# A change to a kernel

A Trainium2 kernel in raw Bass. Each change is traced through the code before it is run; then its result is given, and at the end why.

## The inputs

From the reference program:

~~~python
kernel_name = 'mk_conv_preact_d1_conv_nchw384_f7a290'
_drawn_inputs = setup_inputs
def setup_inputs(seed: int = 0):
    np.random.seed(seed)
    _w = jnp.asarray
    def _rec_inputs():
        import jax
        import jax.numpy as jnp
        _gk = jax.random.key(seed)
        x = 7.572e-06 + 1 * jax.random.normal(jax.random.fold_in(_gk, 1), (32, 384, 28, 28), jnp.float32)
        return x
    x = _rec_inputs()
    def _L0_conv_setup():
        import jax, jax.numpy as jnp
        import numpy as np
        B, C, H, W = (32, 384, 28, 28)
        E, HID, K = (4, 384, 2)
        key = jax.random.key(seed)
        ks = jax.random.split(key, 5)
        x = jax.random.normal(ks[0], (B, C, H, W), jnp.float32)
        gate_w = jax.random.normal(ks[1], (C, E), jnp.float32) * 0.02
        gate_b = jnp.zeros((E,), jnp.float32)
        w1 = jax.random.normal(ks[2], (E, HID, C), jnp.float32) * 0.02
        b1 = jnp.zeros((E, HID), jnp.float32)
        w2 = jax.random.normal(ks[3], (E, C, HID), jnp.float32) * 0.02
        b2 = jnp.zeros((E, C), jnp.float32)
        return {'x': x, 'gate_w': gate_w, 'gate_b': gate_b, 'w1': w1, 'b1': b1, 'w2': w2, 'b2': b2}
    _L0_conv_all = _L0_conv_setup()
    _L0_conv_in = {k: v for k, v in _L0_conv_all.items() if k in ('gate_w', 'gate_b', 'w1', 'b1', 'w2', 'b2', )}
    del _L0_conv_all
    return {
        "x": x,
        "L0_conv_gate_w": _L0_conv_in["gate_w"],
        "L0_conv_gate_b": _L0_conv_in["gate_b"],
        "L0_conv_w1": _L0_conv_in["w1"],
        "L0_conv_b1": _L0_conv_in["b1"],
        "L0_conv_w2": _L0_conv_in["w2"],
        "L0_conv_b2": _L0_conv_in["b2"],
    }
def setup_inputs(seed=0):
    import zlib
    import numpy as np
    out = dict(_drawn_inputs(seed))
    spreads = {'L0_conv_gate_b': (0.0, 0.1), 'L0_conv_b1': (0.0, 0.1), 'L0_conv_b2': (0.0, 0.1)}
    factors = {}
    for name, (base, spread) in spreads.items():
        noise = np.random.default_rng([zlib.crc32(name.encode()), seed]).standard_normal(out[name].shape)
        drawn = base * np.exp(spread * noise) if base else spread * noise
        out[name] = jnp.asarray(drawn.astype(out[name].dtype))
    for name, factor in factors.items():
        out[name] = (out[name] * factor).astype(out[name].dtype)
    return out
~~~

## The kernel

This version passes the check below. Parts that the changes do not touch are left out, as marked.

~~~python
import concourse.bass as bass
from concourse import mybir
from contextlib import ExitStack
B, C, PIX = 32, 384, 784
E, HID = 4, 384
P = 128
NJ = C // P
NK = HID // P
HALVES = 2
HALF = PIX // HALVES
T = 512
TILES = B * PIX // T
SLOTS = 3
GROUPS_PER_32 = 8
GN_EPS = 1e-5
QUART = PIX // 4
GJ = -(-QUART // 32)
ROWS = E + 1
UNITS = TILES * E
CHUNKS = UNITS * NK
TILE_CHUNKS = E * NK
ZB = 4
RING = 2 * NK
HIDS = 3
EARLY = 5
WARM = 9
SCAN_LINKS = 35
LEAD = 26
def pieces(t):
    parts, at = [], T * t
    while at < T * (t + 1):
        b, lo = divmod(at, PIX)
        n = min(PIX - lo, T * (t + 1) - at)
        parts.append((b, lo, n, at - T * t))
        at += n
    return parts
PIECES = [len(pieces(t)) for t in range(TILES)]
def parts_to(t):
    return sum(PIECES[:t + 1])
def slot_parts(t):
    return sum(PIECES[t % 2:t + 1:2])
def first_tile(n):
    return n * PIX // T
def last_tile(n):
    return ((n + 1) * PIX - 1) // T
def conv_moe(nc, x, gate_w, gate_b, w1, b1, w2, b2, out):
    f32, f32r, i32 = mybir.dt.float32, mybir.dt.float32r, mybir.dt.int32
    ALU, ACT, AX = mybir.AluOpType, mybir.ActivationFunctionType, mybir.AxisListType
# ... lines 49 to 51 left out
    with ctx:
        def sb(name, shape, dt=f32):
            return ctx.enter_context(nc.sbuf_tensor(name, shape, dt))
        def pb(name, shape):
            return ctx.enter_context(nc.psum_tensor(name, shape, f32))
        def sem(name):
            return ctx.enter_context(nc.semaphore(name))
# ... lines 59 to 67 left out
        gw_pad = sb("gw_pad", [P, NJ, 32])
        gb = sb("gb", [P, E])
# ... lines 70 to 75 left out
        w_in = sb("w_in", [P, 3, NJ * HID])
        slab = NJ * HID
        def slab_of(tile, i):
            return tile[:, i * slab:(i + 1) * slab]
# ... lines 80 to 82 left out
        w1_in = [slab_of(rows_flat, 0), slab_of(rows_flat, 1), slab_of(res_flat, 0), w_in[:, 0]]
        w2_in = [res_flat[:, NJ * T:NJ * T + slab], slab_of(hid_flat, 0), w_in[:, 1], w_in[:, 2]]
        early = rows[:, 1, 0:EARLY]
        st6 = sb("st6", [P, NJ * HALVES, 6])
        st = sb("st", [P, 2, 32])
        stT = sb("stT", [P, 2, GROUPS_PER_32, 4])
        pad = sb("pad", [1, 1])
# ... lines 90 to 98 left out
        norm = sb("norm", [P, 2, 32])
        lg_rows = sb("lg_rows", [P, GJ * 32])
        lg_pix = sb("lg_pix", [P, GJ, 32])
        lg = sb("lg", [P, GJ, E])
        lg_max = sb("lg_max", [P, GJ])
        ex = sb("ex", [P, GJ, E])
        ssum = sb("ssum", [P, GJ])
        score = sb("score", [P, GJ, E])
        pair_hi = sb("pair_hi", [P, GJ, 2])
        pair_lo = sb("pair_lo", [P, GJ, 2])
        top1 = sb("top1", [P, GJ])
        top2 = sb("top2", [P, GJ])
        mid = sb("mid", [P, 2, GJ])
        gap = sb("gap", [P, GJ])
        zexp = sb("zexp", [P, GJ])
        den = sb("den", [P, GJ])
        w_second = sb("w_second", [P, GJ])
        wpix = sb("wpix", [P, GJ, 32])
        wrow = sb("wrow", [P, GJ * 32])
        wtmp = sb("wtmp", [P, GJ, E])
        order = sb("order", [P, GJ, E])
        pick = sb("pick", [P, GJ, E])
        pick_max = sb("pick_max", [P, GJ])
        onehot = sb("onehot", [P, 2, GJ, E])
        rest = sb("rest", [P, GJ, E])
# ... lines 124 to 126 left out
        present = sb("present", [P, 2 * E])
# ... lines 128 to 133 left out
        g_ps = pb("g_ps", [P, 512])
        rows_dram = nc.dram_tensor("rows_dram", (32, B * PIX), f32).ap()
# ... lines 136 to 157 left out
        wrow_ready = sem("wrow_ready")
        rows_written = sem("rows_written")
# ... lines 160 to 162 left out
        gap_ready = sem("gap_ready")
        gexp_ready = sem("gexp_ready")
# ... lines 165 to 172 left out
                self.gate_ready = sem(pre + "gate_ready")
                self.gate_copied = sem(pre + "gate_copied")
                self.logit_ready = sem(pre + "logit_ready")
                self.exp_ready = sem(pre + "exp_ready")
                self.cnt_ready = sem(pre + "cnt_ready")
                self.cnt_summed = sem(pre + "cnt_summed")
        main = Sems("")
        scan = Sems("scan_")
        scan_step = sem("scan_step")
        scan_free = sem("scan_free")
        def half(h):
            return slice(h * HALF, (h + 1) * HALF)
        def load_x(sp, s, b, q, h):
            sp.dma_start(x_raw[:, q, :, half(h)], x_v[b][:, :, half(h)]).then_inc(s.x_loaded[q][h], 16)
        class Links:
            def __init__(self, eng, s, base):
                self.eng, self.s, self.base, self.n = eng, s, base, 0
            def inc(self, ins):
                self.n += 1
                ins.then_inc(self.s, 1)
            def wait(self):
                self.eng.wait_ge(self.s, self.base + self.n)
            def link(self, ins):
                self.inc(ins)
                self.wait()
        def stats(dve, s, loads, q, h, lk):
            dve.wait_ge(s.x_loaded[q][h], loads * 16)
            for j in range(NJ):
                ins = nc.vector.bn_stats(st6[:, HALVES * j + h], x_raw[:, q, j, half(h)])
            lk.inc(ins)
        def group_stats(dve, s, n, lk):
            lk.wait()
            nc.vector.memset(pad[:, :], 0.0)
            lk.link(nc.vector.bn_aggr(st[:, :, 0], st6[:, :, :].rearrange("p a b -> p (a b)")))
            lk.link(nc.vector.transpose(stT[:, :, :, :].rearrange("p a g f -> p (a g f)"),
                                        st[:, :, :].rearrange("p a b -> p (a b)")))
            lk.link(nc.vector.tensor_reduce(gsum[:, :], stT[:, 0], AX.X, ALU.add))
            lk.link(nc.vector.tensor_scalar(gmean[:, :], gsum[:, :], 0.25, None, ALU.mult))
            lk.link(nc.vector.tensor_tensor(dev[:, :, :], stT[:, 0],
                                            gmean[:, :].unsqueeze(2).to_broadcast([P, GROUPS_PER_32, 4]),
                                            ALU.subtract))
            lk.link(nc.vector.tensor_tensor(dev2[:, :, :], dev[:, :, :], dev[:, :, :], ALU.mult))
            lk.link(nc.vector.tensor_tensor(dev[:, :, :], dev2[:, :, :], stT[:, 1], ALU.add))
            lk.link(nc.vector.tensor_reduce(gvar[:, :], dev[:, :, :], AX.X, ALU.add))
            nc.vector.tensor_scalar(gvar_eps[:, :], gvar[:, :], 0.25, GN_EPS, ALU.mult,
                                    ALU.add).then_inc(s.var_ready, 1)
# ... lines 219 to 221 left out
        def norm_columns(dve, s, n, lk):
            lk.inc(nc.vector.tensor_copy(back[:, 0], gmean[:, :].unsqueeze(2).to_broadcast([P, GROUPS_PER_32, 4])))
            dve.wait_ge(s.rstd_ready, n + 1)
            lk.link(nc.vector.tensor_copy(back[:, 1], rstd[:, :].unsqueeze(2).to_broadcast([P, GROUPS_PER_32, 4])))
            lk.link(nc.vector.transpose(norm[:, :, :].rearrange("p a b -> p (a b)"),
                                        back[:, :, :, :].rearrange("p a g f -> p (a g f)")))
        def normalise(dve, s, n, q, lo, hi):
            xs = x_raw[:, q, :, lo:hi]
            nc.vector.tensor_scalar(xs, xs, norm[:, 0, 0:1], norm[:, 1, 0:1],
                                    ALU.subtract, ALU.mult).then_inc(s.xn_ready, 1)
        def split_x_hi(act, t, i):
            b, lo, n, at = pieces(t)[i]
            act.wait_ge(main.xn_ready, HALVES * b + (1 if lo + n <= HALF or t == 0 else 2))
            if t >= 2:
                act.wait_ge(z_ready, TILE_CHUNKS * (t - 1))
            nc.scalar.copy(x_hi[:, t % 2, :, at:at + n], x_raw[:, b % SLOTS, :, lo:lo + n]).then_inc(
                main.xhi_ready, 1)
        def split_x_lo(dve, t, i):
            b, lo, n, at = pieces(t)[i]
            dve.wait_ge(main.xhi_ready, parts_to(t - 1) + i + 1)
            nc.vector.tensor_tensor(x_lo[:, t % 2, :, at:at + n], x_raw[:, b % SLOTS, :, lo:lo + n],
                                    x_hi[:, t % 2, :, at:at + n].bitcast(f32), ALU.subtract).then_inc(
                main.xlo_ready, 1)
        def gate_product(pe, s, n, q):
            pe.wait_ge(s.xn_ready, HALVES * (n + 1))
            for j in range(NJ):
                for g in range(4):
                    ins = nc.tensor.matmul(g_ps[32 * g:32 * (g + 1), 0:QUART], gw_pad[:, j],
                                           x_raw[:, q, j, g * QUART:(g + 1) * QUART],
                                           start=(j == 0), stop=(j == NJ - 1), tile_position=(0, 32 * g))
            ins.then_inc(s.gate_ready, 1)
        def gate_copy(act, s, n):
            act.wait_ge(s.gate_ready, n + 1)
            nc.scalar.copy(lg_rows[:, 0:QUART], g_ps[:, 0:QUART]).then_inc(s.gate_copied, 1)
        def over_experts(ap):
            return ap.unsqueeze(2).to_broadcast([P, GJ, E])
        def over_pixels(ap):
            return ap.unsqueeze(1).to_broadcast([P, GJ, E])
        def gate_logits(dve, s, n, lk):
            dve.wait_ge(s.gate_copied, n + 1)
            lk.link(nc.vector.transpose(lg_pix[:, :, :].rearrange("p c r -> p (c r)"), lg_rows[:, :]))
            lk.link(nc.vector.tensor_tensor(lg[:, :, :], lg_pix[:, :, 0:E], over_pixels(gb[:, :]), ALU.add))
            lk.link(nc.vector.tensor_reduce(lg_max[:, :], lg[:, :, :], AX.X, ALU.max))
            nc.vector.tensor_tensor(lg[:, :, :], lg[:, :, :], over_experts(lg_max[:, :]),
                                    ALU.subtract).then_inc(s.logit_ready, 1)
        def gate_exp(act, s, n):
            act.wait_ge(s.logit_ready, n + 1)
            nc.scalar.activation(ex[:, :, :], lg[:, :, :], ACT.Exp).then_inc(s.exp_ready, 1)
        def gate_top2(dve, s, n, lk):
            dve.wait_ge(s.exp_ready, n + 1)
            lk.link(nc.vector.tensor_reduce(ssum[:, :], ex[:, :, :], AX.X, ALU.add))
            lk.link(nc.vector.reciprocal(lg_max[:, :], ssum[:, :]))
            lk.link(nc.vector.tensor_tensor(score[:, :, :], ex[:, :, :], over_experts(lg_max[:, :]), ALU.mult))
            lk.inc(nc.vector.tensor_tensor(pair_hi[:, :, :], score[:, :, 0:2], score[:, :, 2:4], ALU.max))
            lk.link(nc.vector.tensor_tensor(pair_lo[:, :, :], score[:, :, 0:2], score[:, :, 2:4], ALU.min))
            lk.inc(nc.vector.tensor_tensor(top1[:, :], pair_hi[:, :, 0], pair_hi[:, :, 1], ALU.max))
            lk.inc(nc.vector.tensor_tensor(mid[:, 0], pair_hi[:, :, 0], pair_hi[:, :, 1], ALU.min))
            lk.link(nc.vector.tensor_tensor(mid[:, 1], pair_lo[:, :, 0], pair_lo[:, :, 1], ALU.max))
            lk.link(nc.vector.tensor_tensor(top2[:, :], mid[:, 0], mid[:, 1], ALU.max))
        def gate_gap(dve):
            nc.vector.tensor_tensor(gap[:, :], top2[:, :], top1[:, :], ALU.subtract).then_inc(gap_ready, 1)
        def gate_gap_exp(act, n):
            act.wait_ge(gap_ready, n + 1)
            nc.scalar.activation(zexp[:, :], gap[:, :], ACT.Exp).then_inc(gexp_ready, 1)
        def gate_weights(dve, n, lk):
            dve.wait_ge(gexp_ready, n + 1)
            lk.link(nc.vector.tensor_scalar(den[:, :], zexp[:, :], 1.0, None, ALU.add))
            lk.link(nc.vector.reciprocal(wpix[:, :, E], den[:, :]))
            lk.link(nc.vector.tensor_tensor(w_second[:, :], zexp[:, :], wpix[:, :, E], ALU.mult))
        def gate_coefs(lk, ready):
            lk.inc(nc.vector.tensor_tensor(wpix[:, :, 0:E], over_pixels(present[:, 0:E]),
                                           over_experts(wpix[:, :, E]), ALU.mult))
            lk.link(nc.vector.tensor_tensor(wtmp[:, :, :], over_pixels(present[:, E:2 * E]),
                                            over_experts(w_second[:, :]), ALU.mult))
            lk.link(nc.vector.tensor_tensor(wpix[:, :, 0:E], wpix[:, :, 0:E], wtmp[:, :, :], ALU.add))
            nc.vector.transpose(wrow[:, :], wpix[:, :, :].rearrange("p c r -> p (c r)")).then_inc(ready, 1)
        def count_picks(dve, lk):
            for rank, (sc, top) in enumerate(((score, top1), (rest, top2))):
                lk.link(nc.vector.tensor_tensor(pick[:, :, :], sc[:, :, :], over_experts(top[:, :]), ALU.is_equal))
                lk.link(nc.vector.tensor_tensor(pick[:, :, :], pick[:, :, :], order[:, :, :], ALU.mult))
                lk.link(nc.vector.tensor_reduce(pick_max[:, :], pick[:, :, :], AX.X, ALU.max))
                lk.link(nc.vector.scalar_tensor_tensor(onehot[:, rank], pick[:, :, :], 0.5,
                                                       over_experts(pick_max[:, :]), ALU.max, ALU.is_equal))
                if rank == 0:
                    lk.link(nc.vector.scalar_tensor_tensor(
                        rest[:, :, :], onehot[:, 0], -2.0, score[:, :, :], ALU.mult, ALU.add))
        def add_picks(dve, picks):
            return nc.vector.tensor_reduce(picks, onehot[:, :, :, :].rearrange("p r c e -> p r e c"), AX.X, ALU.add)
        def sum_counts(pe, s):
            pe.wait_ge(s.cnt_ready, 1)
            nc.tensor.matmul(g_ps[:, 0:2 * E], ones[:, :], cnt[:, :, :].rearrange("p r e -> p (r e)"),
                             start=True, stop=True).then_inc(s.cnt_summed, 1)
# ... lines 314 to 316 left out
        def weight_lo(dve, which, e):
            src, hi, lo, ready = ((w1_in, w1_hi, w1_lo, w1lo_ready), (w2_in, w2_hi, w2_lo, w2lo_ready))[which]
            dve.wait_ge(whi_ready[which], e + 1)
            nc.vector.tensor_tensor(lo[:, e].rearrange("p j d -> p (j d)"), src[e],
                                    hi[:, e].rearrange("p j d -> p (j d)").bitcast(f32),
                                    ALU.subtract).then_inc(ready, 1)
        def mm1_early(pe, u, chunks, terms, counts=False):
            for i, term in enumerate(terms):
                if term == "hl":
                    pe.wait_ge(main.xlo_ready, 1)
                if term == "lh":
                    pe.wait_ge(w1lo_ready, u + 1)
                if term == "hh":
                    pe.wait_ge(main.xhi_ready, 1)
                    pe.wait_ge(whi_ready[0], u + 1)
                for k in chunks:
                    q = NK * u + k
                    if i == 0 and q >= ZB:
                        pe.wait_ge(early_done, q - ZB + 1)
                    ks = slice(k * P, (k + 1) * P)
                    for j in range(NJ):
                        w = (w1_hi, w1_lo)[term[0] == "l"][:, u, j, ks]
                        x = (x_hi, x_lo)[term[1] == "l"][:, 0, j]
                        ins = nc.tensor.matmul(z_ps[:, q % ZB], w, x, start=(i == 0 and j == 0),
                                               stop=(i == 2 and j == NJ - 1))
                    if counts and i == 0 and k == 0:
                        sum_counts(pe, main)
                    if i == 2:
                        ins.then_inc(z_ready, 1)
        def mm1(pe, u):
            t, e = divmod(u, E)
            if t == 0:
                pe.wait_ge(w1lo_ready, 1 + e)
            if e == 0:
                pe.wait_ge(main.xlo_ready, parts_to(t))
            for k in range(NK):
                q = NK * u + k
                if q < ZB + EARLY:
                    pe.wait_ge(early_done, q - ZB + 1)
                else:
                    pe.wait_ge(scaled, q - ZB + 1)
                z = z_ps[:, q % ZB]
                ks = slice(k * P, (k + 1) * P)
                for j in range(NJ):
                    hi, lo = x_hi[:, t % 2, j], x_lo[:, t % 2, j]
                    nc.tensor.matmul(z, w1_hi[:, e, j, ks], lo, start=(j == 0), stop=False)
                    nc.tensor.matmul(z, w1_lo[:, e, j, ks], hi, start=False, stop=False)
                    ins = nc.tensor.matmul(z, w1_hi[:, e, j, ks], hi, start=False, stop=(j == NJ - 1))
                ins.then_inc(z_ready, 1)
        def mm2(pe, u):
            t, e = divmod(u, E)
            tail = u == UNITS - 1
            if t == 0:
                pe.wait_ge(w2lo_ready, 1 + e)
            for k in range(NK):
                slot = (NK * u + k) % RING
                pe.wait_ge(hlo_ready, NK * u + k + 1)
                for m in range(NJ):
                    y = y_ps[:, m]
                    ms = slice(m * P, (m + 1) * P)
                    first, last = e == 0 and k == 0, e == E - 1 and k == NK - 1
                    if first and t:
                        pe.wait_ge(out_ready, t * NJ - NJ + m + 1)
                    nc.tensor.matmul(y, w2_hi[:, e, k, ms], h_lo[:, slot], start=first, stop=False)
                    nc.tensor.matmul(y, w2_lo[:, e, k, ms], h_hi[:, slot], start=False, stop=False)
                    ins = nc.tensor.matmul(y, w2_hi[:, e, k, ms], h_hi[:, slot], start=False, stop=last)
                    if tail and k == NK - 1:
                        ins.then_inc(tail_product, 1)
            if not tail:
                ins.then_inc(unit_done, 1)
# ... lines 387 to 416 left out
        def add_bias(dve, t, lk):
            dve.wait_ge(res_loaded[t % 2], slot_parts(t) * 16)
            for m in range(NJ):
                xs = res[:, t % 2, m]
                lk.inc(nc.vector.scalar_tensor_tensor(xs, rows[:, t % 2, E], bias_gap[:, m:m + 1], xs,
                                                      ALU.mult, ALU.add))
        def add_product(dve, t, lk):
# ... lines 424 to 426 left out
            for m in range(NJ):
# ... lines 428 to 430 left out
                nc.vector.scalar_tensor_tensor(xs, y_ps[:, m], bias01[:, 1, m:m + 1], xs,
                                               ALU.add, ALU.add).then_inc(out_ready, 1)
        def store(sp, t):
            sp.wait_ge(out_ready, NJ * (t + 1))
            for b, lo, n, at in pieces(t):
                sp.dma_start(out_v[b][:, :, lo:lo + n], res[:, t % 2, :, at:at + n]).then_inc(stored, 16)
        def load_res(sp, t):
            if t >= 2:
                sp.wait_ge(stored, 16 * parts_to(t - 2))
            for b, lo, n, at in pieces(t):
                sp.dma_start(res[:, t % 2, :, at:at + n], x_v[b][:, :, lo:lo + n]).then_inc(res_loaded[t % 2], 16)
        def rows_out(sp, n):
            sp.wait_ge(wrow_ready, n + 1)
            sp.dma_start(rows_dram[:, n * PIX:(n + 1) * PIX].rearrange("r (g i) -> g r i", g=4),
                         wrow[:, 0:QUART]).then_inc(rows_written, 16)
        def rows_in(sp, t):
            sp.wait_ge(rows_written, 16 * (pieces(t)[-1][0] + 1))
            if t >= 2:
                sp.wait_ge(scaled, TILE_CHUNKS * (t - 1))
            sp.dma_start(rows[:, t % 2], rows_dram[0:ROWS, T * t:T * (t + 1)].unsqueeze(0).to_broadcast(
                [P, ROWS, T])).then_inc(rows_loaded[t % 2], 16)
        def place_of(sp, n):
            before = n - SLOTS
            sp.wait_ge(main.xlo_ready, parts_to(last_tile(before) - 1) + 1)
            sp.wait_ge(main.gate_ready, before + 1)
        def preparing(q):
            for n in range(2, B):
                off = q - (TILE_CHUNKS * first_tile(n) - LEAD)
                if -8 <= off <= 15:
                    yield n, off
        block = ctx.enter_context(nc.Block())
        @block.vector
        def _(dve):
# ... lines 464 to 470 left out
            for e in range(E):
                ins = nc.vector.memset(order[:, :, e:e + 1], float(E - e))
            ins.then_inc(const_ready, 1)
            dve.wait_ge(const_ready, 1)
            nc.vector.memset(order[:, GJ - 1:GJ], 0.0).then_inc(const_ready, 1)
            dve.wait_ge(const_ready, 2)
            for g in range(4):
                for e in range(E):
                    ins = nc.vector.memset(order[32 * g:32 * g + QUART % 32, GJ - 1:GJ, e:e + 1], float(E - e))
            ins.then_inc(const_ready, 1)
            dve.wait_ge(const_ready, 3)
            for i in range(NJ * HALVES):
# ... lines 483 to 535 left out
            def biases(lk):
                for rank in range(2):
                    lk.inc(nc.vector.tensor_scalar(bias01[:, rank], b2_sb[:, 0], present[:, E * rank:E * rank + 1],
                                                   None, ALU.mult))
                for e in range(1, E):
                    lk.wait()
                    for rank in range(2):
                        lk.inc(nc.vector.scalar_tensor_tensor(
                            bias01[:, rank], b2_sb[:, e], present[:, E * rank + e:E * rank + e + 1],
                            bias01[:, rank], ALU.mult, ALU.add))
                lk.wait()
                lk.link(nc.vector.tensor_tensor(bias_gap[:, :], bias01[:, 0], bias01[:, 1], ALU.subtract))
            for q in range(CHUNKS):
# ... lines 549 to 577 left out
                if q == 9:
                    biases(lk)
                    add_bias(dve, 0, lk)
                for n, off in preparing(q):
                    if off == 0:
                        stats(dve, main, n // SLOTS + (n % SLOTS > 0), n % SLOTS, 0, lk)
                    if off == 1:
                        stats(dve, main, n // SLOTS + (n % SLOTS > 0), n % SLOTS, 1, lk)
                        group_stats(dve, main, n, lk)
                    if off == 3:
                        norm_columns(dve, main, n, lk)
                        normalise(dve, main, n, n % SLOTS, 0, HALF)
                    if off == 4:
                        normalise(dve, main, n, n % SLOTS, HALF, PIX)
                    if off == 10:
                        gate_logits(dve, main, n, lk)
                    if off == 11:
                        gate_top2(dve, main, n, lk)
                        gate_gap(dve)
                    if off == 13:
                        gate_weights(dve, n, lk)
                        gate_coefs(lk, wrow_ready)
                for i in range(2):
                    if r == 2 + i and t and t < TILES - 1 and i < PIECES[t + 1]:
                        split_x_lo(dve, t + 1, i)
            add_product(dve, TILES - 1, lk)
        @block.scalar
        def _(act):
            def weight_hi(which, e):
                src, hi, loaded = ((w1_in, w1_hi, w1_loaded), (w2_in, w2_hi, w2_loaded))[which]
                act.wait_ge(loaded[e], 16)
                nc.scalar.copy(hi[:, e].rearrange("p j d -> p (j d)"), src[e]).then_inc(whi_ready[which], 1)
            weight_hi(0, 0)
            weight_hi(0, 1)
            split_x_hi(act, 0, 0)
            weight_hi(0, 2)
            gate_copy(act, main, 0)
            gate_exp(act, main, 0)
            weight_hi(0, 3)
            act.wait_ge(small_loaded, 48)
            gate_gap_exp(act, 0)
            weight_hi(1, 0)
            for q in range(3):
                relu_early(act, q)
            weight_hi(1, 1)
            weight_hi(1, 2)
            relu_early(act, 3)
            weight_hi(1, 3)
            relu_early(act, 4)
            split_x_hi(act, 1, 0)
            act.wait_ge(flag_ready, 1)
            flag = act.value_load(missing[0:1, 0:1], min_val=0, max_val=1)
            with act.If(flag > 0):
                with act.Fori(1, B) as b:
                    n = b - 1
                    gate_copy(act, scan, n)
                    gate_exp(act, scan, n)
            for q in range(CHUNKS):
                t, r = divmod(q, TILE_CHUNKS)
                split_h_hi(act, q)
                if q == 6:
                    split_x_hi(act, 1, 1)
                if q == 7:
                    gate_copy(act, main, 1)
                    gate_exp(act, main, 1)
                    gate_gap_exp(act, 1)
                for n, off in preparing(q):
                    if off == 9:
                        gate_copy(act, main, n)
                    if off == 10:
                        gate_exp(act, main, n)
                    if off == 12:
                        gate_gap_exp(act, n)
                for i in range(2):
                    if r == 1 + i and t and t < TILES - 1 and i < PIECES[t + 1]:
                        split_x_hi(act, t + 1, i)
        @block.gpsimd
        def _(pool):
            pool.wait_ge(const_ready, 1)
            inverse_std(pool, main, 0)
            pool.wait_ge(flag_ready, 1)
            flag = pool.value_load(missing[0:1, 0:1], min_val=0, max_val=1)
            with pool.If(flag > 0):
                with pool.Fori(1, B) as b:
                    inverse_std(pool, scan, b - 1)
            for n in range(1, B):
                inverse_std(pool, main, n)
        @block.sync
        def _(sp):
            for j in range(NJ):
                sp.dma_start(x_raw[:, 0, j], x_v[0][:, j]).then_inc(first_loaded[j], 16)
            sp.dma_start(w1_in[0], w1[:, 0]).then_inc(w1_loaded[0], 16)
            sp.dma_start(gw_in[:, :, :], gate_w.rearrange("(p j) e -> p j e", j=NJ)).then_inc(gw_loaded, 16)
            sp.dma_start(w1_in[1], w1[:, 1]).then_inc(w1_loaded[1], 16)
            sp.dma_start(gb[:, :], gate_b.unsqueeze(0).to_broadcast([P, E])).then_inc(small_loaded, 16)
            sp.dma_start(b1_sb[:, :, :], b1).then_inc(small_loaded, 16)
            sp.dma_start(w1_in[2], w1[:, 2]).then_inc(w1_loaded[2], 16)
            sp.dma_start(b2_sb[:, :, :], b2).then_inc(small_loaded, 16)
            sp.dma_start(w1_in[3], w1[:, 3]).then_inc(w1_loaded[3], 16)
            for e in range(E):
                sp.dma_start(w2_in[e], w2[:, e]).then_inc(w2_loaded[e], 16)
            for h in range(HALVES):
                load_x(sp, main, 1, 1, h)
            sp.wait_ge(flag_ready, 1)
            flag = sp.value_load(missing[0:1, 0:1], min_val=0, max_val=1)
            with sp.If(flag > 0):
                with sp.Fori(1, B) as b:
                    sp.wait_ge(scan_free, b)
                    for h in range(HALVES):
                        load_x(sp, scan, b, 2, h)
                sp.wait_ge(wrow_again, 1)
            rows_out(sp, 0)
            sp.wait_ge(w1lo_ready, 2)
            sp.wait_ge(rows_written, 16)
            row = rows_dram[0:1, 0:T].unsqueeze(0).to_broadcast([P, 1, T])
            sp.dma_start(rows[:, 0, 0:1], row).then_inc(first_row_loaded, 16)
            for lo, hi in ((1, 3), (3, ROWS)):
                some = rows_dram[lo:hi, 0:T].unsqueeze(0).to_broadcast([P, hi - lo, T])
                sp.dma_start(rows[:, 0, lo:hi], some).then_inc(rows_loaded[0], 16)
            sp.wait_ge(w1lo_ready, 3)
            load_res(sp, 0)
            for h in range(HALVES):
                load_x(sp, main, 2, 2, h)
            sp.wait_ge(w2lo_ready, 1)
            load_res(sp, 1)
            for q in range(CHUNKS):
                t, r = divmod(q, TILE_CHUNKS)
                if r == 2 and t == 0:
                    rows_out(sp, 1)
                    sp.wait_ge(scaled, EARLY)
                    rows_in(sp, 1)
                if r == 2 and t and t < TILES - 1:
                    rows_in(sp, t + 1)
                if r == 4 and t:
                    store(sp, t - 1)
                if r == 5 and t and t < TILES - 1:
                    load_res(sp, t + 1)
                for n, off in preparing(q):
                    if off == -6 and n > 2:
                        place_of(sp, n)
                        for h in range(HALVES):
                            load_x(sp, main, n, n % SLOTS, h)
                    if off == 13:
                        rows_out(sp, n)
            for m in range(NJ):
                sp.wait_ge(out_ready, NJ * (TILES - 1) + m + 1)
                sp.dma_start(out_v[B - 1][:, m, PIX - T:PIX], res[:, (TILES - 1) % 2, m]).then_inc(stored, 16)
            sp.wait_ge(stored, 16 * (parts_to(TILES - 2) + NJ))
        @block.tensor
        def _(pe):
            pe.wait_ge(gw_ready, 1)
            pe.wait_ge(main.var_ready, 1)
            for _ in range(WARM):
                nc.tensor.matmul(g_ps[:, 0:P], ones[:, :], ones[:, :], start=True, stop=True)
            gate_product(pe, main, 0, 0)
            mm1_early(pe, 0, range(NK), ("hh", "lh", "hl"))
            mm1_early(pe, 1, range(NK), ("hh", "hl", "lh"), counts=True)
            mm1_early(pe, 2, range(NK), ("hh", "hl", "lh"))
            pe.wait_ge(flag_ready, 1)
            flag = pe.value_load(missing[0:1, 0:1], min_val=0, max_val=1)
            with pe.If(flag > 0):
                with pe.Fori(1, B) as b:
                    gate_product(pe, scan, b - 1, 2)
                sum_counts(pe, scan)
            for u in range(UNITS):
                for n in range(2, B):
                    if NK * u == TILE_CHUNKS * first_tile(n) - LEAD + 8:
                        gate_product(pe, main, n, n % SLOTS)
                if 1 < u < UNITS - 1:
                    mm1(pe, u + 1)
                if u == 2:
                    gate_product(pe, main, 1, 1)
                mm2(pe, u)
def kernel(x, L0_conv_gate_w, L0_conv_gate_b, L0_conv_w1, L0_conv_b1, L0_conv_w2, L0_conv_b2):
    import numpy as np
    import concourse.bacc as bacc
    from concourse.bass_utils import run_bass_kernel_spmd
    w1 = np.asarray(L0_conv_w1).reshape(E, HID, P, NJ).transpose(2, 0, 3, 1)
    w2 = np.asarray(L0_conv_w2).reshape(E, P, NJ, NK, P).transpose(4, 0, 3, 2, 1).reshape(P, E, NK, C)
    b1 = np.asarray(L0_conv_b1).reshape(E, NK, P).transpose(2, 0, 1)
    b2 = np.asarray(L0_conv_b2).reshape(E, P, NJ).transpose(1, 0, 2)
    arrays = {"x": x, "gate_w": L0_conv_gate_w, "gate_b": L0_conv_gate_b, "w1": w1, "b1": b1, "w2": w2, "b2": b2}
    arrays = {f"in_{k}": np.ascontiguousarray(v) for k, v in arrays.items()}
    nc = bacc.Bacc("TRN2", target_bir_lowering=False, num_devices=1)
    args = [nc.dram_tensor(k, v.shape, mybir.dt.from_np(v.dtype), kind="ExternalInput").ap()
            for k, v in arrays.items()]
    out = nc.dram_tensor("out", arrays["in_x"].shape, mybir.dt.float32, kind="ExternalOutput").ap()
    conv_moe(nc, *args, out)
    r = run_bass_kernel_spmd(nc, [arrays], core_ids=[0])
    return r.results[0]["out"]
~~~

## The check

Each version is built for the chip and then run in the instruction-level simulator with its race detector on. The run must end, and the outputs must be finite and agree with the reference within bounds. A version can fail by a data race, a semaphore race, a deadlock, NaN or inf, wrong values, a read of memory that it has not written, or a refusal by the build. The simulator fills memory that was never written with NaN and refuses most reads of bytes that still belong to an earlier tile. The race detector takes semaphore waits and drains, with what follows from them, as order. Queue order serves between TensorE's matmuls and transposes, except in the row-tile case below; on another engine it does not order a compute instruction's write after an earlier compute instruction's read, whatever the distance. It also counts as data races, when nothing orders them, two engines on one PSUM bank and 32-partition quadrant, reads included; two matmuls from different row tiles of one tiling mode into one bank and quadrant; and two Pool instructions in which different Q7 cores both read or both write the same 16 partitions, the cores being counted from each operand's start partition. A wait on an engine's compute instruction covers its earlier compute instructions. Most reads of SBUF or PSUM bytes last written under another tensor's name are refused, padding included.

## Change 1, to the kernel above

~~~diff
--- before.py
+++ after.py
@@ -15,6 +15,7 @@
 GN_EPS = 1e-5
 QUART = PIX // 4
 GJ = -(-QUART // 32)
+PJ = 2 * GJ
 ROWS = E + 1
 UNITS = TILES * E
 CHUNKS = UNITS * NK
@@ -25,7 +26,6 @@
 EARLY = 5
 WARM = 9
 SCAN_LINKS = 35
-LEAD = 26
 def pieces(t):
     parts, at = [], T * t
     while at < T * (t + 1):
@@ -39,6 +39,8 @@
     return sum(PIECES[:t + 1])
 def slot_parts(t):
     return sum(PIECES[t % 2:t + 1:2])
+def gate_of(n):
+    return n if n < 2 else 1 + n // 2
 def first_tile(n):
     return n * PIX // T
 def last_tile(n):
@@ -83,6 +85,10 @@
         w1_in = [slab_of(rows_flat, 0), slab_of(rows_flat, 1), slab_of(res_flat, 0), w_in[:, 0]]
         w2_in = [res_flat[:, NJ * T:NJ * T + slab], slab_of(hid_flat, 0), w_in[:, 1], w_in[:, 2]]
         early = rows[:, 1, 0:EARLY]
+        def pair_of(half):
+            return w_in[:, half // 2, (half % 2) * PJ * 32:(half % 2 + 1) * PJ * 32]
+        lg_rows2, wrow2 = pair_of(0), pair_of(1)
+        lg_pix2, wpix2 = [pair_of(i).rearrange("p (c r) -> p c r", r=32) for i in (2, 3)]
         st6 = sb("st6", [P, NJ * HALVES, 6])
         st = sb("st", [P, 2, 32])
         stT = sb("stT", [P, 2, GROUPS_PER_32, 4])
@@ -99,23 +105,22 @@
         norm = sb("norm", [P, 2, 32])
         lg_rows = sb("lg_rows", [P, GJ * 32])
         lg_pix = sb("lg_pix", [P, GJ, 32])
-        lg = sb("lg", [P, GJ, E])
-        lg_max = sb("lg_max", [P, GJ])
-        ex = sb("ex", [P, GJ, E])
-        ssum = sb("ssum", [P, GJ])
-        score = sb("score", [P, GJ, E])
-        pair_hi = sb("pair_hi", [P, GJ, 2])
-        pair_lo = sb("pair_lo", [P, GJ, 2])
-        top1 = sb("top1", [P, GJ])
-        top2 = sb("top2", [P, GJ])
-        mid = sb("mid", [P, 2, GJ])
-        gap = sb("gap", [P, GJ])
-        zexp = sb("zexp", [P, GJ])
-        den = sb("den", [P, GJ])
-        w_second = sb("w_second", [P, GJ])
+        lg = sb("lg", [P, PJ, E])
+        lg_max = sb("lg_max", [P, PJ])
+        ex = sb("ex", [P, PJ, E])
+        ssum = sb("ssum", [P, PJ])
+        score = sb("score", [P, PJ, E])
+        pair_hi = sb("pair_hi", [P, PJ, 2])
+        pair_lo = sb("pair_lo", [P, PJ, 2])
+        top1 = sb("top1", [P, PJ])
+        top2 = sb("top2", [P, PJ])
+        mid = sb("mid", [P, 2, PJ])
+        gap = sb("gap", [P, PJ])
+        zexp = sb("zexp", [P, PJ])
+        den = sb("den", [P, PJ])
+        w_second = sb("w_second", [P, PJ])
         wpix = sb("wpix", [P, GJ, 32])
         wrow = sb("wrow", [P, GJ * 32])
-        wtmp = sb("wtmp", [P, GJ, E])
         order = sb("order", [P, GJ, E])
         pick = sb("pick", [P, GJ, E])
         pick_max = sb("pick_max", [P, GJ])
@@ -242,69 +247,77 @@
             nc.vector.tensor_tensor(x_lo[:, t % 2, :, at:at + n], x_raw[:, b % SLOTS, :, lo:lo + n],
                                     x_hi[:, t % 2, :, at:at + n].bitcast(f32), ALU.subtract).then_inc(
                 main.xlo_ready, 1)
-        def gate_product(pe, s, n, q):
+        def gate_product(pe, s, n, q, at=0):
             pe.wait_ge(s.xn_ready, HALVES * (n + 1))
             for j in range(NJ):
                 for g in range(4):
-                    ins = nc.tensor.matmul(g_ps[32 * g:32 * (g + 1), 0:QUART], gw_pad[:, j],
+                    ins = nc.tensor.matmul(g_ps[32 * g:32 * (g + 1), at:at + QUART], gw_pad[:, j],
                                            x_raw[:, q, j, g * QUART:(g + 1) * QUART],
                                            start=(j == 0), stop=(j == NJ - 1), tile_position=(0, 32 * g))
-            ins.then_inc(s.gate_ready, 1)
+            return ins
         def gate_copy(act, s, n):
             act.wait_ge(s.gate_ready, n + 1)
             nc.scalar.copy(lg_rows[:, 0:QUART], g_ps[:, 0:QUART]).then_inc(s.gate_copied, 1)
-        def over_experts(ap):
-            return ap.unsqueeze(2).to_broadcast([P, GJ, E])
-        def over_pixels(ap):
-            return ap.unsqueeze(1).to_broadcast([P, GJ, E])
-        def gate_logits(dve, s, n, lk):
+        def gate_copy_pair(act, i):
+            act.wait_ge(main.gate_ready, i + 1)
+            nc.scalar.copy(lg_rows2.rearrange("p (i w) -> p i w", i=2)[:, :, 0:QUART],
+                           g_ps[:, 0:2 * QUART].rearrange("p (i w) -> p i w", i=2)).then_inc(main.gate_copied, 1)
+        def over_experts(ap, c=GJ):
+            return ap.unsqueeze(2).to_broadcast([P, c, E])
+        def over_pixels(ap, c=GJ):
+            return ap.unsqueeze(1).to_broadcast([P, c, E])
+        def gate_logits(dve, s, n, lk, c=GJ):
             dve.wait_ge(s.gate_copied, n + 1)
-            lk.link(nc.vector.transpose(lg_pix[:, :, :].rearrange("p c r -> p (c r)"), lg_rows[:, :]))
-            lk.link(nc.vector.tensor_tensor(lg[:, :, :], lg_pix[:, :, 0:E], over_pixels(gb[:, :]), ALU.add))
-            lk.link(nc.vector.tensor_reduce(lg_max[:, :], lg[:, :, :], AX.X, ALU.max))
-            nc.vector.tensor_tensor(lg[:, :, :], lg[:, :, :], over_experts(lg_max[:, :]),
+            pix, src = (lg_pix2, lg_rows2) if c == PJ else (lg_pix[:, :, :], lg_rows[:, :])
+            lk.link(nc.vector.transpose(pix.rearrange("p c r -> p (c r)"), src))
+            lk.link(nc.vector.tensor_tensor(lg[:, 0:c], pix[:, :, 0:E], over_pixels(gb[:, :], c), ALU.add))
+            lk.link(nc.vector.tensor_reduce(lg_max[:, 0:c], lg[:, 0:c], AX.X, ALU.max))
+            nc.vector.tensor_tensor(lg[:, 0:c], lg[:, 0:c], over_experts(lg_max[:, 0:c], c),
                                     ALU.subtract).then_inc(s.logit_ready, 1)
-        def gate_exp(act, s, n):
+        def gate_exp(act, s, n, c=GJ):
             act.wait_ge(s.logit_ready, n + 1)
-            nc.scalar.activation(ex[:, :, :], lg[:, :, :], ACT.Exp).then_inc(s.exp_ready, 1)
-        def gate_top2(dve, s, n, lk):
+            nc.scalar.activation(ex[:, 0:c], lg[:, 0:c], ACT.Exp).then_inc(s.exp_ready, 1)
+        def gate_top2(dve, s, n, lk, c=GJ):
             dve.wait_ge(s.exp_ready, n + 1)
-            lk.link(nc.vector.tensor_reduce(ssum[:, :], ex[:, :, :], AX.X, ALU.add))
-            lk.link(nc.vector.reciprocal(lg_max[:, :], ssum[:, :]))
-            lk.link(nc.vector.tensor_tensor(score[:, :, :], ex[:, :, :], over_experts(lg_max[:, :]), ALU.mult))
-            lk.inc(nc.vector.tensor_tensor(pair_hi[:, :, :], score[:, :, 0:2], score[:, :, 2:4], ALU.max))
-            lk.link(nc.vector.tensor_tensor(pair_lo[:, :, :], score[:, :, 0:2], score[:, :, 2:4], ALU.min))
-            lk.inc(nc.vector.tensor_tensor(top1[:, :], pair_hi[:, :, 0], pair_hi[:, :, 1], ALU.max))
-            lk.inc(nc.vector.tensor_tensor(mid[:, 0], pair_hi[:, :, 0], pair_hi[:, :, 1], ALU.min))
-            lk.link(nc.vector.tensor_tensor(mid[:, 1], pair_lo[:, :, 0], pair_lo[:, :, 1], ALU.max))
-            lk.link(nc.vector.tensor_tensor(top2[:, :], mid[:, 0], mid[:, 1], ALU.max))
-        def gate_gap(dve):
-            nc.vector.tensor_tensor(gap[:, :], top2[:, :], top1[:, :], ALU.subtract).then_inc(gap_ready, 1)
-        def gate_gap_exp(act, n):
+            lk.link(nc.vector.tensor_reduce(ssum[:, 0:c], ex[:, 0:c], AX.X, ALU.add))
+            lk.link(nc.vector.reciprocal(lg_max[:, 0:c], ssum[:, 0:c]))
+            lk.link(nc.vector.tensor_tensor(score[:, 0:c], ex[:, 0:c], over_experts(lg_max[:, 0:c], c), ALU.mult))
+            lk.inc(nc.vector.tensor_tensor(pair_hi[:, 0:c], score[:, 0:c, 0:2], score[:, 0:c, 2:4], ALU.max))
+            lk.link(nc.vector.tensor_tensor(pair_lo[:, 0:c], score[:, 0:c, 0:2], score[:, 0:c, 2:4], ALU.min))
+            lk.inc(nc.vector.tensor_tensor(top1[:, 0:c], pair_hi[:, 0:c, 0], pair_hi[:, 0:c, 1], ALU.max))
+            lk.inc(nc.vector.tensor_tensor(mid[:, 0, 0:c], pair_hi[:, 0:c, 0], pair_hi[:, 0:c, 1], ALU.min))
+            lk.link(nc.vector.tensor_tensor(mid[:, 1, 0:c], pair_lo[:, 0:c, 0], pair_lo[:, 0:c, 1], ALU.max))
+            lk.link(nc.vector.tensor_tensor(top2[:, 0:c], mid[:, 0, 0:c], mid[:, 1, 0:c], ALU.max))
+        def gate_gap(dve, c=GJ):
+            nc.vector.tensor_tensor(gap[:, 0:c], top2[:, 0:c], top1[:, 0:c], ALU.subtract).then_inc(gap_ready, 1)
+        def gate_gap_exp(act, n, c=GJ):
             act.wait_ge(gap_ready, n + 1)
-            nc.scalar.activation(zexp[:, :], gap[:, :], ACT.Exp).then_inc(gexp_ready, 1)
-        def gate_weights(dve, n, lk):
+            nc.scalar.activation(zexp[:, 0:c], gap[:, 0:c], ACT.Exp).then_inc(gexp_ready, 1)
+        def gate_weights(dve, n, lk, c=GJ):
+            pix = wpix2 if c == PJ else wpix[:, :, :]
             dve.wait_ge(gexp_ready, n + 1)
-            lk.link(nc.vector.tensor_scalar(den[:, :], zexp[:, :], 1.0, None, ALU.add))
-            lk.link(nc.vector.reciprocal(wpix[:, :, E], den[:, :]))
-            lk.link(nc.vector.tensor_tensor(w_second[:, :], zexp[:, :], wpix[:, :, E], ALU.mult))
-        def gate_coefs(lk, ready):
-            lk.inc(nc.vector.tensor_tensor(wpix[:, :, 0:E], over_pixels(present[:, 0:E]),
-                                           over_experts(wpix[:, :, E]), ALU.mult))
-            lk.link(nc.vector.tensor_tensor(wtmp[:, :, :], over_pixels(present[:, E:2 * E]),
-                                            over_experts(w_second[:, :]), ALU.mult))
-            lk.link(nc.vector.tensor_tensor(wpix[:, :, 0:E], wpix[:, :, 0:E], wtmp[:, :, :], ALU.add))
-            nc.vector.transpose(wrow[:, :], wpix[:, :, :].rearrange("p c r -> p (c r)")).then_inc(ready, 1)
+            lk.link(nc.vector.tensor_scalar(den[:, 0:c], zexp[:, 0:c], 1.0, None, ALU.add))
+            lk.link(nc.vector.reciprocal(pix[:, :, E], den[:, 0:c]))
+            lk.link(nc.vector.tensor_tensor(w_second[:, 0:c], zexp[:, 0:c], pix[:, :, E], ALU.mult))
+        def gate_coefs(lk, ready, c=GJ):
+            pix, row = (wpix2, wrow2) if c == PJ else (wpix[:, :, :], wrow[:, :])
+            lk.inc(nc.vector.tensor_tensor(pix[:, :, 0:E], over_pixels(present[:, 0:E], c),
+                                           over_experts(pix[:, :, E], c), ALU.mult))
+            lk.link(nc.vector.tensor_tensor(lg[:, 0:c], over_pixels(present[:, E:2 * E], c),
+                                            over_experts(w_second[:, 0:c], c), ALU.mult))
+            lk.link(nc.vector.tensor_tensor(pix[:, :, 0:E], pix[:, :, 0:E], lg[:, 0:c], ALU.add))
+            nc.vector.transpose(row,
+                                pix.rearrange("p c r -> p (c r)")).then_inc(ready, 1)
         def count_picks(dve, lk):
             for rank, (sc, top) in enumerate(((score, top1), (rest, top2))):
-                lk.link(nc.vector.tensor_tensor(pick[:, :, :], sc[:, :, :], over_experts(top[:, :]), ALU.is_equal))
+                lk.link(nc.vector.tensor_tensor(pick[:, :, :], sc[:, 0:GJ], over_experts(top[:, 0:GJ]), ALU.is_equal))
                 lk.link(nc.vector.tensor_tensor(pick[:, :, :], pick[:, :, :], order[:, :, :], ALU.mult))
                 lk.link(nc.vector.tensor_reduce(pick_max[:, :], pick[:, :, :], AX.X, ALU.max))
                 lk.link(nc.vector.scalar_tensor_tensor(onehot[:, rank], pick[:, :, :], 0.5,
                                                        over_experts(pick_max[:, :]), ALU.max, ALU.is_equal))
                 if rank == 0:
                     lk.link(nc.vector.scalar_tensor_tensor(
-                        rest[:, :, :], onehot[:, 0], -2.0, score[:, :, :], ALU.mult, ALU.add))
+                        rest[:, :, :], onehot[:, 0], -2.0, score[:, 0:GJ], ALU.mult, ALU.add))
         def add_picks(dve, picks):
             return nc.vector.tensor_reduce(picks, onehot[:, :, :, :].rearrange("p r c e -> p r e c"), AX.X, ALU.add)
         def sum_counts(pe, s):
@@ -440,11 +453,13 @@
             for b, lo, n, at in pieces(t):
                 sp.dma_start(res[:, t % 2, :, at:at + n], x_v[b][:, :, lo:lo + n]).then_inc(res_loaded[t % 2], 16)
         def rows_out(sp, n):
-            sp.wait_ge(wrow_ready, n + 1)
+            sp.wait_ge(wrow_ready, gate_of(n) + 1)
+            row = wrow2[:, 32 * GJ * (n % 2):32 * GJ * (n % 2) + QUART] if n > 1 else wrow[:, 0:QUART]
             sp.dma_start(rows_dram[:, n * PIX:(n + 1) * PIX].rearrange("r (g i) -> g r i", g=4),
-                         wrow[:, 0:QUART]).then_inc(rows_written, 16)
+                         row).then_inc(rows_written, 16)
         def rows_in(sp, t):
-            sp.wait_ge(rows_written, 16 * (pieces(t)[-1][0] + 1))
+            last = pieces(t)[-1][0]
+            sp.wait_ge(rows_written, 16 * ((last | 1 if last > 1 else last) + 1))
             if t >= 2:
                 sp.wait_ge(scaled, TILE_CHUNKS * (t - 1))
             sp.dma_start(rows[:, t % 2], rows_dram[0:ROWS, T * t:T * (t + 1)].unsqueeze(0).to_broadcast(
@@ -452,12 +467,12 @@
         def place_of(sp, n):
             before = n - SLOTS
             sp.wait_ge(main.xlo_ready, parts_to(last_tile(before) - 1) + 1)
-            sp.wait_ge(main.gate_ready, before + 1)
+            sp.wait_ge(main.gate_ready, gate_of(before) + 1)
         def preparing(q):
-            for n in range(2, B):
-                off = q - (TILE_CHUNKS * first_tile(n) - LEAD)
-                if -8 <= off <= 15:
-                    yield n, off
+            for n in range(2, B, 2):
+                left = TILE_CHUNKS * first_tile(n) - q
+                if 1 <= left <= 36:
+                    yield n, left
         block = ctx.enter_context(nc.Block())
         @block.vector
         def _(dve):
@@ -578,25 +593,35 @@
                 if q == 9:
                     biases(lk)
                     add_bias(dve, 0, lk)
-                for n, off in preparing(q):
-                    if off == 0:
+                for n, left in preparing(q):
+                    if left == 26:
                         stats(dve, main, n // SLOTS + (n % SLOTS > 0), n % SLOTS, 0, lk)
-                    if off == 1:
+                    if left == 25:
                         stats(dve, main, n // SLOTS + (n % SLOTS > 0), n % SLOTS, 1, lk)
                         group_stats(dve, main, n, lk)
-                    if off == 3:
+                    if left == 23:
                         norm_columns(dve, main, n, lk)
                         normalise(dve, main, n, n % SLOTS, 0, HALF)
-                    if off == 4:
+                    if left == 22:
                         normalise(dve, main, n, n % SLOTS, HALF, PIX)
-                    if off == 10:
-                        gate_logits(dve, main, n, lk)
-                    if off == 11:
-                        gate_top2(dve, main, n, lk)
-                        gate_gap(dve)
-                    if off == 13:
-                        gate_weights(dve, n, lk)
-                        gate_coefs(lk, wrow_ready)
+                    if left == 17:
+                        stats(dve, main, (n + 1) // SLOTS + ((n + 1) % SLOTS > 0), (n + 1) % SLOTS, 0, lk)
+                    if left == 16:
+                        stats(dve, main, (n + 1) // SLOTS + ((n + 1) % SLOTS > 0), (n + 1) % SLOTS, 1, lk)
+                        group_stats(dve, main, n + 1, lk)
+                    if left == 14:
+                        norm_columns(dve, main, n + 1, lk)
+                        normalise(dve, main, n + 1, (n + 1) % SLOTS, 0, HALF)
+                    if left == 13:
+                        normalise(dve, main, n + 1, (n + 1) % SLOTS, HALF, PIX)
+                    if left == 7:
+                        gate_logits(dve, main, gate_of(n), lk, PJ)
+                    if left == 6:
+                        gate_top2(dve, main, gate_of(n), lk, PJ)
+                        gate_gap(dve, PJ)
+                    if left == 4:
+                        gate_weights(dve, gate_of(n), lk, PJ)
+                        gate_coefs(lk, wrow_ready, PJ)
                 for i in range(2):
                     if r == 2 + i and t and t < TILES - 1 and i < PIECES[t + 1]:
                         split_x_lo(dve, t + 1, i)
@@ -641,13 +666,13 @@
                     gate_copy(act, main, 1)
                     gate_exp(act, main, 1)
                     gate_gap_exp(act, 1)
-                for n, off in preparing(q):
-                    if off == 9:
-                        gate_copy(act, main, n)
-                    if off == 10:
-                        gate_exp(act, main, n)
-                    if off == 12:
-                        gate_gap_exp(act, n)
+                for n, left in preparing(q):
+                    if left == 8:
+                        gate_copy_pair(act, gate_of(n))
+                    if left == 7:
+                        gate_exp(act, main, gate_of(n), PJ)
+                    if left == 5:
+                        gate_gap_exp(act, gate_of(n), PJ)
                 for i in range(2):
                     if r == 1 + i and t and t < TILES - 1 and i < PIECES[t + 1]:
                         split_x_hi(act, t + 1, i)
@@ -706,19 +731,24 @@
                     rows_out(sp, 1)
                     sp.wait_ge(scaled, EARLY)
                     rows_in(sp, 1)
-                if r == 2 and t and t < TILES - 1:
-                    rows_in(sp, t + 1)
                 if r == 4 and t:
                     store(sp, t - 1)
                 if r == 5 and t and t < TILES - 1:
                     load_res(sp, t + 1)
-                for n, off in preparing(q):
-                    if off == -6 and n > 2:
+                for n, left in preparing(q):
+                    if left == 32 and n > 2:
                         place_of(sp, n)
                         for h in range(HALVES):
                             load_x(sp, main, n, n % SLOTS, h)
-                    if off == 13:
+                    if left == 20:
+                        place_of(sp, n + 1)
+                        for h in range(HALVES):
+                            load_x(sp, main, n + 1, (n + 1) % SLOTS, h)
+                    if left == 4:
                         rows_out(sp, n)
+                        rows_out(sp, n + 1)
+                if r == 9 and t and t < TILES - 1:
+                    rows_in(sp, t + 1)
             for m in range(NJ):
                 sp.wait_ge(out_ready, NJ * (TILES - 1) + m + 1)
                 sp.dma_start(out_v[B - 1][:, m, PIX - T:PIX], res[:, (TILES - 1) % 2, m]).then_inc(stored, 16)
@@ -729,7 +759,7 @@
             pe.wait_ge(main.var_ready, 1)
             for _ in range(WARM):
                 nc.tensor.matmul(g_ps[:, 0:P], ones[:, :], ones[:, :], start=True, stop=True)
-            gate_product(pe, main, 0, 0)
+            gate_product(pe, main, 0, 0).then_inc(main.gate_ready, 1)
             mm1_early(pe, 0, range(NK), ("hh", "lh", "hl"))
             mm1_early(pe, 1, range(NK), ("hh", "hl", "lh"), counts=True)
             mm1_early(pe, 2, range(NK), ("hh", "hl", "lh"))
@@ -737,16 +767,17 @@
             flag = pe.value_load(missing[0:1, 0:1], min_val=0, max_val=1)
             with pe.If(flag > 0):
                 with pe.Fori(1, B) as b:
-                    gate_product(pe, scan, b - 1, 2)
+                    gate_product(pe, scan, b - 1, 2).then_inc(scan.gate_ready, 1)
                 sum_counts(pe, scan)
             for u in range(UNITS):
-                for n in range(2, B):
-                    if NK * u == TILE_CHUNKS * first_tile(n) - LEAD + 8:
+                for n, left in preparing(NK * u):
+                    if left == 9:
                         gate_product(pe, main, n, n % SLOTS)
+                        gate_product(pe, main, n + 1, (n + 1) % SLOTS, QUART).then_inc(main.gate_ready, 1)
                 if 1 < u < UNITS - 1:
                     mm1(pe, u + 1)
                 if u == 2:
-                    gate_product(pe, main, 1, 1)
+                    gate_product(pe, main, 1, 1).then_inc(main.gate_ready, 1)
                 mm2(pe, u)
 def kernel(x, L0_conv_gate_w, L0_conv_gate_b, L0_conv_w1, L0_conv_b1, L0_conv_w2, L0_conv_b2):
     import numpy as np
~~~

### Trace

**1. The hunks.**
- Constants: `PJ = 2 * GJ` is added and `LEAD` goes. `gate_of(n)` numbers the gate rounds.
- Views `lg_rows2`, `wrow2` lie in `w_in[:, 0]`; `lg_pix2`, `wpix2` lie in `w_in[:, 1]`.
- The `lg` to `w_second` tensors double in width. `wtmp` goes and `lg` takes its role.
- `gate_product` gains a column `at` in `g_ps` and returns its matmul; the callers increment.
- `gate_copy_pair` is added, and the gate helpers take `c`.
- `rows_out`, `rows_in`, `place_of`: new counts. `preparing` now covers pairs by `left`.
- The DVE, ACT, SP and PE loops are rescheduled; `rows_in` moves from r 2 to r 9.

**2. Shapes.** QUART = 196, GJ = 7, PJ = 14, so a view is 448 floats. The second view of each slab ends at 896, below 1152. `lg_rows2` splits as 2 x 224 and the copy fills 0:196 of each. The source `g_ps[:, 0:392]` stays in one 512-float bank. Transposes take [128, 448], which is 14 blocks. `wrow2` slices start at 0 and 224, matching image blocks 0..6 and 7..13. These operands fit.

**3. Unwritten bytes?** Columns 196..223 of `lg_rows2` and columns 5..31 of `wpix2` are never written by the gate. `sp.dma_start(w1_in[3], w1[:, 3])` and the `w2_in[2]` load filled both slabs whole, under the name `w_in`. The padding is therefore finite weights. Its logits give finite softmax values, and `rows_out` sends only 0:QUART. Rows 5..31 go to `rows_dram` but `rows_in` reads `0:ROWS`. No NaN arises here.

**4. Are the weights in `w_in` still needed?** Their readers are `weight_hi` on ACT and `weight_lo` on DVE. `weight_lo` waits for `whi_ready`. The first new write is ACT's pair copy, behind `gate_ready` 3. PE gives that after `xn_ready` 8, a DVE increment far behind the weight work (mm1 and mm2 also need the lo halves). DVE's own later writes follow linked waits covering those reads. Ordered.

**5. Schedule by hand.** For even n, first tiles are 3, 6, 9, ..., 27, 30, 33, 36, 39, 42, 45. The spacing is always 36 chunks, so each q before the last pair's tile has one pair. For n=2 the base is 36: stats at q 10 and 11, normalise at 13 and 14, image 3 load at 16, stats at 19 and 20, normalise at 22 and 23, product at q 27 (u=9), copy at 28, logits at 29, coefficients at 32. For n=30 the base is 540 and the product is at q 531, u=177. `left == 9` always falls on a multiple of 3.

**6. Semaphore counts.** Image 0 gives `gate_ready` 1, image 1 gives 2 at u=2, pair (2,3) gives 3. `gate_of(2)+1 = 3`; `gate_of(30)+1 = 17`, which is two rounds plus fifteen. `gate_copied`, `logit_ready`, `exp_ready`, `gap_ready`, `gexp_ready` and `wrow_ready` each rise once per round. Variance and `xn_ready` remain per image, in order. The load count for image 3 is 1, since image 0 used `first_loaded`.

**7. Is a slot of `x_raw` overwritten early?** Image 3 waits for `xlo_ready` `parts_to(0)+1 = 2` and gate 1: image 0's last piece. Image 4 at q 40 needs tile 3's first piece, split at q 26, and gate 2. Image 5 at q 52 needs tile 4's first piece (q 38) and gate 3 (q 27). In the tightest case the last tile of n-2 is ft(n)-1, whose split is at left 22, before SP's left 20. Images n-1, n, n+1 hold three distinct slots. There is no early overwrite and no cycle.

**8. Does the second image's `start` spoil the first in `g_ps`?** The Trainium skill's PSUM page says that the first-matmul flag clears bits over bank and quadrant, not data. Image n's group is complete before image n+1's begins, and nothing adds to it later. PE's next round waits for `xn_ready` of its pair, issued by DVE after the previous `gate_copied` wait, so ACT's read is behind it. For pair 2 the prior copy is image 1 at q 7. PE writes are in queue order. No collision.

**9. `lg` as scratch.** ACT's exp reads `lg`; DVE waits for `exp_ready` in `gate_top2` before `gate_coefs` writes it. The product write, the add and the next logits are linked. The scan rounds follow the same order. Whether an omitted line still names `wtmp` is not shown.

**10. `wrow2` against the DMA reading it.** Both `rows_out` calls read it at left 4. `rows_in` of tile ft(n) waits `16 * ((last | 1) + 1)`: tile 3 gives 64, tile 6 gives 96, so both DMAs have landed. DVE needs that tile's rows to scale, well before the next transpose 36 chunks later (the wait sits in omitted `scale`). The shared `rows_written` is always waited at its full issued total: tile 2 gives 32, tiles 4 and 5 give 64. No partial count can stand in for another DMA.

**11. Can the later `rows_in` deadlock?** `rows_out` at left 4 waits for DVE's iteration left 4; `rows_in` follows at left 3. DVE would block only if it scaled four chunks ahead. `scale` is omitted, but the `hid` ring has HIDS = 3 slots, which bounds its lookahead. `rows_in(t+1)` still waits `scaled >= 12*t`. `store` and `load_res` now precede it and concern tile t-1, already complete in product order. No cycle appears.

**12. Pair rendezvous.** PE at left 9 waits for normalisation at left 13; DVE there needs z up to about left 13, already issued. ACT copy 8, DVE logits 7, ACT exp 7, top2 6, gap exp 5, weights 4 keep the old spacing. `lg_rows2` is rewritten only after `xn_ready`, behind its linked transpose. `wpix2`'s transpose is covered by later linked waits.

**13. Space.** Large tensors inferred from use: four weight halves 73728, `x_raw` 28224, `x_hi`/`x_lo` 24576, `rows` 20480, `res` 12288, `w_in` 13824, `hid` 6144, `h_hi`/`h_lo` 24576, in all 203840. Small tensors come to about 8500 bytes with the new widths, so about 212400 against about 208 KiB. Net growth is 3x112 + 2x56 + 8x28 + 56 - 112 = 616 bytes. Several declarations are omitted, so no exact total can be formed; the estimate fits narrowly.

**14. Weighing.** No printed line yields a failure. The riskiest new access is the transpose into `wrow2` over a slab that two DMAs read, closed by `last | 1` in `rows_in`. Remaining doubts are the narrow SBUF room and the omitted lines. The forecast is that it should pass.

Verdict before the run: it passes the check (chance of passing: 81 in 100).

### Result

The version passed the check. It also gave the right result on a Trainium2 chip.

## Why change 1 passed

A near version failed with a semaphore race:

~~~text
SemaphoreRace: SP (I-7433) waits for semaphore $132 rows_written >= 48, which can be met by SP (I-7429) (incremented it to 48) and also by SP (I-7431) (incremented it to 64): on hardware the wait may pass after either.
~~~

From that version to this one:

~~~diff
--- before.py
+++ after.py
@@ -459,5 +459,6 @@
                          row).then_inc(rows_written, 16)
         def rows_in(sp, t):
-            sp.wait_ge(rows_written, 16 * (pieces(t)[-1][0] + 1))
+            last = pieces(t)[-1][0]
+            sp.wait_ge(rows_written, 16 * ((last | 1 if last > 1 else last) + 1))
             if t >= 2:
                 sp.wait_ge(scaled, TILE_CHUNKS * (t - 1))
~~~

The change issues two row stores back to back, `rows_out(sp, n)` and `rows_out(sp, n + 1)`. Both increment `rows_written` by 16, and no wait on `rows_written` stands between them; the second call's wait on `wrow_ready` has the same value as the first's and is already met. Tile 3 ends in image 2, so the near version's `16 * (pieces(t)[-1][0] + 1)` waits for 48 while the total already issued is 64. The message names exactly that: `rows_written >= 48`, met by an increment to 48 and by one to 64.

The Trainium skill's DMA page says why this matters. Each DMA's 16 does not land at once and its engines finish independently, so early increments of image 3's store could fill the count before image 2's rows have all landed.

`last | 1 if last > 1 else last` rounds the image up to its pair's second member. Tile 3 then waits for 64 and tile 6 for 96. For every pair, the three tiles from `first_tile(n)` on end in image n or n + 1, so all three wait for `16 * (n + 2)`. The next pair's stores are issued only just before the following tile's `rows_in`, so that value is the whole issued total. Images 0 and 1 are stored singly and keep 16 and 32.

The rule comes from the message, and the DMA page supports it.

The trace in hindsight. The forecast was right. Step 10 decided it, with `last | 1` and the totals 32, 64 and 96, which recount correctly. The schedule (q 10 to 32 for image 2's pair, q 531 for the last product), the slot waits, the 203840 bytes and the 616 bytes of growth all hold.

Steps 10, 11 and 12 leaned on the omitted `scale` and on assumed lookahead. Step 9 left open an unseen `wtmp`. Step 13's "about 8500 bytes" was an estimate. The result settles these doubts as outcomes: the build fits, no name is missing, and the run ends without a race on `wrow2`. It does not show which unseen line orders them.

To carry over. When a change issues two DMAs back to back on one shared semaphore, recompute every wait on it. Each threshold should equal the full total issued by then, unless the increments beyond it are ordered after those it counts, because with both DMAs in flight a lower value can be met by a mix of their increments.
